# Pre-activation binary convolution block with paired-channel normalization and nine-tap involution

A Trainium2 kernel in raw Bass, and a series of changes to it. Each change is traced through the code, then its result is given.

Each tile holds 128 rows of `x` and is worked in four quarters of nine taps, 36 units a tile. Every engine walks the same counter `g` in `units`, and `COURSE`, `EARLY` and the delays say at which `g` a step of a tile enters that engine's in-order queue. PE does the depthwise, pointwise and tap matmuls, ScalarE the signs and most statistics, VectorE the shuffles and the tap products. Pool adds the product planes in `prod` (VectorE's `pair` adds the ninth product in the quarters that `on_pool` leaves out) and puts each quarter into a slot of `ob`, except that PE and VectorE finish the very last quarter. The sync queue loads `xb` and stores `ob` to `out_t`, and explicit semaphores give every order between engines.

## The inputs

The reference program's inputs, by name, type and shape:

~~~text
x: float32 [32, 64, 56, 56]
L0_conv_dw_weight: float32 [64, 1, 3, 3]
L0_conv_prelu1_a: float32 [64]
L0_conv_bn1_gamma: float32 [64]
L0_conv_bn1_beta: float32 [64]
L0_conv_bn1_mean: float32 [64]
L0_conv_bn1_var: float32 [64]
L0_conv_pw_weight: float32 [64, 64]
L0_conv_prelu2_a: float32 [64]
L0_conv_bn2_gamma: float32 [64]
L0_conv_bn2_beta: float32 [64]
L0_conv_bn2_mean: float32 [64]
L0_conv_bn2_var: float32 [64]
L1_conv_W: float32 [576, 64]
L1_conv_b: float32 [576]
~~~

## The kernel

This version passes the check below. Parts that the changes do not touch are left out, as marked.

~~~python
from contextlib import ExitStack
import concourse.bass as bass
from concourse import mybir
F32 = mybir.dt.float32
BF16 = mybir.dt.bfloat16
FP16 = mybir.dt.float16
U32 = mybir.dt.uint32
ALU = mybir.AluOpType
ACT = mybir.ActivationFunctionType
AX = mybir.AxisListType
P = 128
RING = 4
X_RING = 3
EPS = 1e-5
def preact_involution_kernel(nc, x, dw, a1, gam1, bet1, mu1, var1, pw, a2, gam2, bet2, mu2, var2, W, b, out):
    B, C, H, WD = x.shape
    KK = 9
    NPIX = H * WD
    TILES = B * C // P
    ROWS = 7
    CH = ROWS * WD
    CHUNKS = H // ROWS
    QUARTERS = CHUNKS // 2
    QP = 2 * CH
    QR = 2 * ROWS
    HP, WP = H + 2, WD + 2
    UNITS = QUARTERS * KK
    SLOTS = 3
    JOBS = CHUNKS // 2
    N_GROUP = 2 * NPIX
    BUFS = 3
    PLANES = 9
    PAIR_K = KK - 1
# ... lines 34 to 36 left out
    with ExitStack() as ctx:
        def sb(name, shape, dt):
            return ctx.enter_context(nc.sbuf_tensor(name, shape, dt))
        def sem(name):
            return ctx.enter_context(nc.semaphore(name))
        xb = sb("xb", [P, X_RING, NPIX], F32)
        signs = sb("signs", [P, 2, HP, WP], BF16)
        q = sb("q", [P, 2, HP, WP], F32)
        mirror = sb("mirror", [P, 2, QUARTERS, ROWS, WP], F32)
        unused = sb("unused", [P, NPIX], BF16)
        ab = sb("ab", [P, 2, 2, 2, CH], BF16)
        prod = sb("prod", [P, BUFS, PLANES, QP], F32)
        ob = sb("ob", [P, 2, QP], F32)
        st = sb("st", [P, RING, 29], F32)
        prm_rows = sb("prm_rows", [10, P], F32)
        prm = sb("prm", [P, 10], F32)
        ident = sb("ident", [P, P], FP16)
        ident_bf = sb("ident_bf", [P, P], BF16)
        pw_k = sb("pw_k", [P, P], BF16)
        dw_diag = sb("dw_diag", [P, KK, P], BF16)
        pw_block = sb("pw_block", [P, P], BF16)
        pw_a = sb("pw_a", [P, P], BF16)
        pw_b = sb("pw_b", [P, P], BF16)
        ident_sg = sb("ident_sg", [P, P], BF16)
        pw_a_sg = sb("pw_a_sg", [P, P], BF16)
# ... lines 62 to 69 left out
        RAW = KK * C + C + 2 * KK
        raw = prod[:, 0, 0, 0:RAW]
        LARGE = KK * C + KK
# ... lines 73 to 75 left out
        tap_ps = ctx.enter_context(nc.psum_tensor("tap_ps", [P, SLOTS, 2, 512], F32))
        dw_ps = ctx.enter_context(nc.psum_tensor("dw_ps", [P, 2, 512], F32))
# ... lines 78 to 86 left out
        sums = sb("sums", [P, 2, JOBS], F32)
        scaled = sb("scaled", [P, JOBS], F32)
        squares = sb("squares", [P, JOBS], F32)
        scaled_squares = sb("scaled_squares", [P, JOBS], F32)
        def c_(n):
            return col[:, n:n + 1]
        def two(n):
            return col[:, n:n + 2]
        def p_(n):
            return prm[:, n:n + 1]
        signed_in, rows_in, w_in, prm_turned = sem("signed_in"), sem("rows_in"), sem("w_in"), sem("prm_turned")
        ident_ready, ident32_ready, pads_ready, half_ready = sem("ident_ready"), sem("ident32_ready"), sem("pads_ready"), sem("half_ready")
        rows_too, diag_ready = sem("rows_too"), sem("diag_ready")
        squared = sem("squared")
        x_first, sum0_half, signs_part = sem("x_first"), sem("sum0_half"), sem("signs_part")
        pool_set, dve_set, act_set = sem("pool_set"), sem("dve_set"), sem("act_set")
        var_eps_ready, rs_ready, signs_ready, signs_set = sem("var_eps_ready"), sem("rs_ready"), sem("signs_ready"), sem("signs_set")
        bias_ready, w_turned, pw_turned, k_ready, pwk_ready = sem("bias_ready"), sem("w_turned"), sem("pw_turned"), sem("k_ready"), sem("pwk_ready")
        consts_ready, w_copied = sem("consts_ready"), sem("w_copied")
        x_loaded = [sem(f"x_loaded{i}") for i in range(X_RING)]
        sum0_done, nm0_done, sq0_done, var0_done, r0_done = sem("sum0_done"), sem("nm0_done"), sem("sq0_done"), sem("var0_done"), sem("r0_done")
        signs_done, inv_z_done, ratio_done = sem("signs_done"), sem("inv_z_done"), sem("ratio_done")
        sum1_done, nm1_done, sq1_done, var1_done, r1_done = sem("sum1_done"), sem("nm1_done"), sem("sq1_done"), sem("var1_done"), sem("r1_done")
        shuffled = [sem(f"shuffled_{name}") for name in ("mean0", "var0", "mean1", "var1")]
        pow0_done, pow1_done, r0_step, r1_step = sem("pow0_done"), sem("pow1_done"), sem("r0_step"), sem("r1_step")
# ... lines 112 to 120 left out
        stored = [sem("stored0"), sem("stored1")]
        def wait(eng, s, value):
            if value > 0:
                eng.wait_ge(s, value)
        class Tile:
            def __init__(self, n):
                self.n, self.slot, self.x_slot, self.par = n, n % RING, n % X_RING, n % 2
                self.first, self.last = n == 0, n == TILES - 1
            def count(self, per, plus=0):
                return self.n * per + plus
            def rounds(self, per=16):
                return (self.n // X_RING + 1) * per
        def tiles(place, g, delay=0):
            for n in range(TILES):
                if UNITS * n + EARLY.get(n, {}).get(place, COURSE[place]) + delay == g:
                    yield Tile(n)
        def jobs(g, delay):
            for j in range(JOBS):
                for t in tiles(f"job{j}", g, delay):
                    yield t, j
        def quarters(g, delay):
            qq, rest = divmod(g - delay, KK)
            if not rest and 0 <= qq < TILES * QUARTERS:
                yield Tile(qq // QUARTERS), qq % QUARTERS
        def taps(g):
            if 0 <= g < TILES * UNITS:
                yield Tile(g // UNITS), g % UNITS
        units = range(-2 * UNITS - 4, TILES * UNITS + 2 * UNITS)
        def quarter(t, qq):
            return t.n * QUARTERS + qq
        def dve_sums(t):
            return t.n == 1
        def on_pool(g):
            return g % 2 == 1 and g < (TILES - 1) * QUARTERS
        def pooled(g):
            return sum(on_pool(n) for n in range(g + 1))
        def kept(g):
            return g + 1 - pooled(g)
        def planes(g):
            return [prod[:, g % BUFS, n, :] for n in range(PLANES)]
        def in_ring(t, j):
            return t.first and j % 2 == 1
        def dw_banks(t, j):
            return tap_ps[:, slots["dw", j][0], :, :] if in_ring(t, j) else dw_ps[:, :, :]
# ... lines 165 to 186 left out
        def rows3(ap):
            return ap.rearrange("p (a b) -> p a b", b=WD)
        def once(place, g):
            return PROLOGUE[place] == g
        def row(eng, n, v, landed=rows_in):
            eng.dma_start(prm_rows[n:n + 1, :].rearrange("o (s c) -> o s c", s=2),
                          v.rearrange("(o c) -> o c", o=1).unsqueeze(1).broadcast_to([1, 2, C])).then_inc(landed, 16)
        block = ctx.enter_context(nc.Block())
        @block.sync
        def _(sp):
            row(sp, 4, var1)
            sp.dma_start(dw_raw, dw.rearrange("c a i j -> c (a i j)").unsqueeze(0).broadcast_to([2, C, KK])).then_inc(signed_in, 16)
            sp.dma_start(pw_raw, pw.unsqueeze(0).broadcast_to([2, C, C])).then_inc(signed_in, 16)
            sp.dma_start(xb[:, 0, 0:NPIX // 2], x_t[0, :, 0:NPIX // 2]).then_inc(x_first, 16)
            sp.dma_start(xb[:, 0, NPIX // 2:NPIX], x_t[0, :, NPIX // 2:NPIX]).then_inc(x_loaded[0], 16)
            sp.dma_start(xb[:, 1, :], x_t[1]).then_inc(x_loaded[1], 16)
            sp.dma_start(w_raw.rearrange("p (k i) -> p k i", k=KK),
                         W.rearrange("(c k) i -> c k i", k=KK).unsqueeze(0).broadcast_to([2, C, KK, C])).then_inc(w_in, 16)
            sp.dma_start(b_raw, b.rearrange("(c k) -> c k", k=KK).unsqueeze(0).broadcast_to([2, C, KK])).then_inc(w_in, 16)
            for n in range(2, X_RING):
                sp.dma_start(xb[:, n, :], x_t[n]).then_inc(x_loaded[n], 16)
            def store(t, qq):
                if t.last and qq == QUARTERS - 1:
                    sp.wait_ge(last_summed, 2)
                else:
                    sp.wait_ge(summed, quarter(t, qq) + 1)
                sp.dma_start(out_t[t.n, :, qq * QP:(qq + 1) * QP],
                             ob[:, qq % 2, :]).then_inc(stored[qq % 2], 16)
            def mirror_half(t, half):
                wait(sp, q_done, t.count(2, half + 1))
                for side in range(2):
                    own, other = slice(side * C, side * C + C), slice(P - C - side * C, P - side * C)
                    of_quarters = q[other, t.par, 1:1 + H, :].rearrange("p (q s r) w -> p q s r w", s=2, r=ROWS)
                    sp.dma_start(mirror[own, t.par, 2 * half:2 * half + 2, :, :],
                                 of_quarters[:, 2 * half:2 * half + 2, side, :, :]).then_inc(mirrored[half], 16)
            def load(t):
                sp.wait_ge(q_done, t.count(2, 2 - 2 * X_RING))
                sp.dma_start(xb[:, t.x_slot, :], x_t[t.n]).then_inc(x_loaded[t.x_slot], 16)
            for g in units:
                for t, qq in quarters(g, OUT_DELAY + 1):
                    store(t, qq)
                for half in range(2):
                    for t in tiles(f"q{half}", g, 1):
                        if half == 0:
                            wait(sp, taps_ready, t.count(UNITS, -UNITS))
                        mirror_half(t, half)
                for t in tiles("load", g):
                    if t.n >= X_RING:
                        load(t)
            for s in stored:
                sp.wait_ge(s, 16 * 2 * TILES)
        @block.gpsimd
        def _(pool):
            pool.memset(ident_f32[:], 0.0).then_inc(pool_set, 1)
            pool.memset(ident[:], 0.0).then_inc(pool_set, 1)
            pool.memset(minus_half[:], -0.5).then_inc(pool_set, 1)
            pool.memset(pw_block[:], 0.0).then_inc(half_ready, 1)
            for n, v in ((0, a1), (7, bet2), (8, mu2)):
                row(pool, n, v, rows_too)
            pool.wait_ge(pool_set, 3)
            pool.affine_select(out=ident_f32[:], in_=ident_f32[:], compare_op=ALU.not_equal, fill=1.0, base=0,
                               pattern=[[-1, P]], channel_multiplier=1).then_inc(ident32_ready, 1)
            pool.affine_select(out=ident[:], in_=ident[:], compare_op=ALU.not_equal, fill=1.0, base=0,
# ... lines 250 to 253 left out
            def s_(t, n):
                return st[:, t.slot, n:n + 1]
            def rstd(t, shuf, own, other, var, var_done, power, pow_done):
                wait(pool, shuf, t.count(1, 1))
                pool.tensor_scalar(s_(t, var), s_(t, own), s_(t, other), EPS * N_GROUP, ALU.add, ALU.add).then_inc(var_done, 1)
                wait(pool, var_done, t.count(1, 1))
                pool.tensor_tensor(s_(t, power), s_(t, var), minus_half[:, 0:1], ALU.pow).then_inc(pow_done, 1)
            def rstd0(t):
                rstd(t, shuffled[1], SQ0, SHV0, VAR0, var0_done, RP0, pow0_done)
            def rstd1(t):
                rstd(t, shuffled[3], SQ1, SHV1, VARIANCE1, var1_done, RP1, pow1_done)
            def fold(t, qq):
                g = quarter(t, qq)
                wait(pool, prod_done, KK * g + 6)
                pool.dma_start(prod[:, g % BUFS, 3:6, :], prod[:, g % BUFS, 0:3, :], accum_op=ALU.add,
                               max_dma_last_dim=6 * QP).then_inc(folded[g % BUFS], 16)
            def add67(t, qq):
                g = quarter(t, qq)
                pr = planes(g)
                if on_pool(g):
                    pool.wait_ge(prod_done, KK * g + 8)
                    pool.tensor_tensor(pr[6], pr[6], pr[7], ALU.add).then_inc(summed67_first, 1)
                else:
                    pool.wait_ge(paired, kept(g))
                    pool.tensor_tensor(pr[6], pr[6], pr[7], ALU.add).then_inc(summed67, 1)
            def add68(t, qq):
                g = quarter(t, qq)
                pr = planes(g)
                if on_pool(g):
                    pool.wait_ge(summed67_first, pooled(g))
                    pool.wait_ge(mean_added, pooled(g))
                    pool.tensor_tensor(pr[6], pr[6], pr[8], ALU.add).then_inc(summed67, 1)
            def add45(t, qq):
                g = quarter(t, qq)
                pr = planes(g)
                pool.wait_ge(folded[g % BUFS], 16 * (g // BUFS + 1))
                pool.tensor_tensor(pr[4], pr[4], pr[5], ALU.add).then_inc(summed45, 1)
            def add36(t, qq):
                g = quarter(t, qq)
                pr = planes(g)
                pool.wait_ge(summed67, g + 1)
                pool.tensor_tensor(pr[3], pr[3], pr[6], ALU.add).then_inc(summed36, 1)
            def final(t, qq):
                g = quarter(t, qq)
                pr = planes(g)
                wait(pool, stored[qq % 2], t.count(16 * 2, 16 * (qq // 2)))
                pool.wait_ge(summed45, g + 1)
                pool.wait_ge(summed36, g + 1)
                pool.tensor_tensor(ob[:, qq % 2, :], pr[3], pr[4], ALU.add).then_inc(summed, 1)
            for g in units:
                for what, delay in ((fold, FOLD_DELAY), (add67, ADD67_DELAY), (add68, ADD68_DELAY), (add45, ADD45_DELAY),
                                    (add36, ADD36_DELAY), (final, OUT_DELAY)):
                    for t, qq in quarters(g, delay):
                        if not (t.last and qq == QUARTERS - 1):
                            what(t, qq)
                for t in tiles("rstd0", g):
                    rstd0(t)
                for t in tiles("rstd1", g):
                    rstd1(t)
        @block.tensor
        def _(pe):
            pe.wait_ge(ident32_ready, 1)
            pe.wait_ge(rows_in, 16 * 7)
            pe.wait_ge(rows_too, 16 * 3)
            pe.matmul(tap_ps[:, 0, 0, 0:10], prm_rows[:], ident_f32[0:10, 0:10], start=True, stop=True).then_inc(prm_turned, 1)
            pe.wait_ge(ident_ready, 1)
            pe.wait_ge(signs_ready, 3)
            pe.matmul(tap_ps[:, 2, 0, 0:P], pw_block[:], ident_bf[:], start=True, stop=True)
            pe.matmul(tap_ps[:, 2, 0, P:2 * P], pw_block[:], ident_sg[:], start=True, stop=True).then_inc(pw_turned, 1)
            def turn_w():
                pe.wait_ge(w_in, 16 * 2)
                pe.wait_ge(ab_done, JOBS)
                for k in range(KK):
                    for side in range(2):
                        own = slice(side * C, side * C + C)
                        last = pe.matmul(dw_ps[own, k // 8, (k % 8) * C:(k % 8) * C + C], w_raw[own, k * C:k * C + C],
                                         ident_f32[own, own], start=True, stop=True)
                last.then_inc(w_turned, 1)
            def wait_slot(kind, number):
                before = slots[kind, number][1]
# ... lines 334 to 361 left out
            def add_to_last(k):
                g = TILES * QUARTERS - 1
                pe.wait_ge(ab_done, TILES * JOBS)
                pe.wait_ge(prod_done, KK * g + k + 1)
                for half in range(2):
                    mm = pe.matmul(dw_ps[:, half, 0:CH], ident_f32[:], prod[:, g % BUFS, k, half * CH:half * CH + CH],
                                   start=(k == 0), stop=(k == PAIR_K - 3))
                if k == PAIR_K - 3:
                    mm.then_inc(last_added, 1)
            def depthwise(t, j, taps):
                if t.n < 2 and taps.start == 0:
                    pe.wait_ge(signs_part, j + 1 if t.first else 5 + j // 2)
                    if t.n == 1 and j == 0:
                        pe.wait_ge(w_copied, 1)
# ... lines 376 to 378 left out
                if taps.start == 0:
                    if in_ring(t, j):
                        wait_slot("dw", j)
                    else:
                        wait(pe, ab_done, j - 1 if t.first else t.count(JOBS, j))
                for k in taps:
                    dy, dx = divmod(k, 3)
# ... lines 386 to 410 left out
                mm.then_inc(pw_ready, 1)
            def add_h(t, j):
                slot = slots["job", t.count(JOBS, j)][0]
                pe.wait_ge(relu_done, t.count(JOBS, j + 1))
                for n, pw_n in enumerate((pw_a_sg, pw_b_sg)):
                    for chunk in range(2):
                        own = slice(chunk * C, chunk * C + C)
                        for image in range(2):
                            to = slice(image * C, image * C + C)
                            mm = pe.matmul(tap_ps[to, slot, chunk, 0:CH], pw_n[own, own], ab[own, j % 2, n, image, :],
                                           start=False, stop=(n == 1), skip_group_check=True)
                mm.then_inc(h_ready, 1)
            pe.wait_ge(diag_ready, 1)
            for g in units:
                if once("turn_w", g):
                    turn_w()
                for t, u in taps(g):
                    unit(t, u)
                    if t.last and u in ADD_TO_LAST:
                        for k in ADD_TO_LAST[u]:
                            add_to_last(k)
                for part in range(3):
                    for t, j in jobs(g, part):
                        depthwise(t, j, range(3 * part, 3 * part + 3))
                for t, j in jobs(g, PW_DELAY):
# ... lines 436 to 439 left out
        def _(act):
            def acts(o, i, f, **kw):
                return nc.scalar.activation(o, i, f, **kw)
# ... lines 443 to 445 left out
            act.wait_ge(half_ready, 1)
            acts(dws[:], dw_raw, ACT.Sign).then_inc(act_set, 1)
            acts(pw_block[0:C, 0:C], pw_raw[0:C, :], ACT.Sign)
            acts(pw_block[C:P, C:P], pw_raw[C:P, :], ACT.Sign).then_inc(signs_ready, 1)
            def s_(t, n):
                return st[:, t.slot, n:n + 1]
            junk = [None]
            def junk_free(done, value):
                if junk[0]:
                    act.wait_ge(*junk[0])
                junk[0] = done, value
            def conv_act(t, j):
                act.wait_ge(dw_ready, t.count(JOBS, j + 1))
                wait(act, h_ready, t.count(JOBS, j - 1))
                if t.first and j == 0:
                    act.wait_ge(signs_set, 1)
                banks = dw_banks(t, j)
                acts(ab[:, j % 2, 0, :, :], banks[:, :, 0:CH], ACT.Sign, scale=c_(A_SC), bias=c_(A_BI))
                acts(ab[:, j % 2, 1, :, :], banks[:, :, 0:CH], ACT.Sign, scale=c_(B_SC), bias=c_(B_BI)).then_inc(ab_done, 1)
            def relu_act(t, j):
                slot = slots["job", t.count(JOBS, j)][0]
                act.wait_ge(pw_ready, t.count(JOBS, j + 1))
                bank = tap_ps[:, slot, :, 0:CH]
                acts(bank, bank, ACT.Relu, scale=c_(NEG_D), bias=c_(NEG_DK)).then_inc(relu_done, 1)
            def sum0_first(t):
                for part, ready in ((SUM0, x_first), (SUM0_B, x_loaded[0])):
                    half = slice(part // SUM0_B * NPIX // 2, (part // SUM0_B + 1) * NPIX // 2)
                    act.wait_ge(ready, 16)
                    acts(unused[:, half], xb[:, 0, half], ACT.Copy, scale=-1.0 / N_GROUP, accum_out=s_(t, part)).then_inc(sum0_half, 1)
                act.wait_ge(sum0_half, 2)
                acts(s_(t, SUM0), s_(t, SUM0), ACT.Identity, bias=s_(t, SUM0_B)).then_inc(sum0_done, 1)
                junk[0] = sum0_half, 2
            def sum0(t):
                if t.first:
                    sum0_first(t)
                    return
                act.wait_ge(x_loaded[t.x_slot], t.rounds())
                junk_free(sum0_done, t.count(1, 1))
                acts(unused[:], xb[:, t.x_slot, :], ACT.Copy, scale=-1.0 / N_GROUP, accum_out=s_(t, SUM0)).then_inc(sum0_done, 1)
            def square0(t):
                junk_free(sq0_done, t.count(1, 1))
                acts(unused[:], xb[:, t.x_slot, :], ACT.Square, bias=s_(t, NM0), accum_out=s_(t, SQ0)).then_inc(sq0_done, 1)
            def sum1(t):
                act.wait_ge(x1_done, t.count(JOBS, JOBS))
                wait(act, sum1_done, t.count(1, 0))
                acts(scaled[:], sums[:, t.par, :], ACT.Identity, scale=s_(t, NEG_ZS), bias=s_(t, HALF_B),
                     accum_out=s_(t, SUM1)).then_inc(sum1_done, 1)
            def square1(t):
                act.wait_ge(shuffled[2], t.count(1, 1))
                acts(s_(t, NM1), s_(t, SUM1), ACT.Identity, bias=s_(t, SH1)).then_inc(nm1_done, 1)
                act.wait_ge(nm1_done, t.count(2, 1))
                acts(s_(t, CEN1), s_(t, ZB), ACT.Identity, bias=s_(t, NM1)).then_inc(nm1_done, 1)
                act.wait_ge(nm1_done, t.count(2, 2))
                junk_free(sq1_done, t.count(1, 1))
                acts(unused[:], xb[:, t.x_slot, :], ACT.Square, scale=s_(t, ZS), bias=s_(t, CEN1), accum_out=s_(t, SQ1)).then_inc(sq1_done, 1)
            def signs_second(a, z):
                acts(signs[:, 1, 1 + a:1 + z, 1:1 + WD], rows3(xb[:, 1, :])[:, a:z, :], ACT.Sign,
                     bias=s_(Tile(1), NM0)).then_inc(signs_part, 1)
            def sign0(t):
                if not dve_sums(t):
                    act.wait_ge(shuffled[0], t.count(1, 1))
                    acts(s_(t, NM0), s_(t, SUM0), ACT.Identity, bias=s_(t, SH0)).then_inc(nm0_done, 1)
                act.wait_ge(nm0_done, t.count(1, 1))
                if t.n == 1:
# ... lines 510 to 519 left out
            def scales0(t):
                act.wait_ge(pow0_done, t.count(1, 1))
                if t.first:
                    act.wait_ge(consts_ready, 1)
                acts(s_(t, R0), s_(t, RP0), ACT.Copy, scale=float(N_GROUP) ** 0.5)
                acts(s_(t, ZS), s_(t, RP0), ACT.Copy, scale=float(N_GROUP) ** 0.5, bias=1.0).then_inc(r0_step, 1)
                act.wait_ge(r0_step, t.count(1, 1))
                acts(s_(t, ZB), s_(t, NM0), ACT.Identity, scale=s_(t, R0), bias=c_(Z_BI))
                acts(s_(t, NEG_ZS), s_(t, ZS), ACT.Copy, scale=-1.0 / N_GROUP).then_inc(r0_done, 1)
                act.wait_ge(r0_done, t.count(1, 1))
                acts(s_(t, HALF_B), s_(t, ZB), ACT.Copy, scale=-0.5 / JOBS)
            def q_pass(t):
                if t.first:
                    act.wait_ge(pads_ready, 8)
                    act.wait_ge(bias_ready, 1)
                act.wait_ge(pow1_done, t.count(1, 1))
                acts(s_(t, QS), s_(t, RP1), ACT.Copy, scale=float(N_GROUP) ** 0.5).then_inc(r1_step, 1)
                acts(s_(t, MEAN1), s_(t, NM1), ACT.Copy, scale=-1.0)
                act.wait_ge(r1_step, t.count(1, 1))
                acts(s_(t, QS_ZS), s_(t, QS), ACT.Copy, scale=s_(t, ZS))
                acts(s_(t, QB), s_(t, CEN1), ACT.Copy, scale=s_(t, QS)).then_inc(r1_done, 1)
                act.wait_ge(r1_done, t.count(1, 1))
                wait(act, prod_done, t.count(UNITS, -UNITS))
            def q_half(t, half):
                a, z = half * H // 2, (half + 1) * H // 2
                acts(q[:, t.par, 1 + a:1 + z, 1:1 + WD], rows3(xb[:, t.x_slot, :])[:, a:z, :], ACT.Identity,
                     scale=s_(t, QS_ZS), bias=s_(t, QB)).then_inc(q_done, 1)
            def centre_bias(t):
                act.wait_ge(inverse_done, t.count(1, 1))
                acts(s_(t, B4), s_(t, INV1), ACT.Identity, bias=bias[:, 4:5]).then_inc(b4_done, 1)
            def add_mean(t, qq):
                g = quarter(t, qq)
                if on_pool(g):
                    act.wait_ge(prod_done, KK * (g + 1))
                    acts(prod[:, g % BUFS, 8, :], prod[:, g % BUFS, 8, :], ACT.Identity, bias=s_(t, MEAN1)).then_inc(mean_added, 1)
            for g in units:
                for t, qq in quarters(g, MEAN_DELAY):
# ... lines 557 to 574 left out
        def _(dve):
            v = nc.vector
            steps = [0]
            def then(ins):
                steps[0] += 1
                ins.then_inc(dve_set, 1)
                dve.wait_ge(dve_set, steps[0])
            def s_(t, n):
                return st[:, t.slot, n:n + 1]
            PAIR = [i ^ 1 for i in range(32)]
            def shuffle(t, ready, own, other, shuf):
                wait(dve, ready, t.count(1, 1))
                v.stream_shuffle(s_(t, other), s_(t, own), PAIR).then_inc(shuf, 1)
            def mean0(t):
                shuffle(t, sum0_done, SUM0, SH0, shuffled[0])
            def sum0(t):
                dve.wait_ge(x_loaded[t.x_slot], t.rounds())
                v.tensor_scalar(centred, xb[:, t.x_slot, :], -1.0 / N_GROUP, None, ALU.mult, ALU.add,
                                accum_out=s_(t, SUM0)).then_inc(sum0_done, 1)
            def square_piece(t, n):
                piece = centred[:, n * QP:(n + 1) * QP]
                then(v.tensor_scalar(piece, xb[:, t.x_slot, n * QP:(n + 1) * QP], s_(t, NM0), None, ALU.add))
                v.scalar_tensor_tensor(piece, piece, 1.0, piece, ALU.mult, ALU.mult,
                                       accum_out=squares[:, n:n + 1]).then_inc(squared, 1)
            def square0(t):
                dve.wait_ge(squared, JOBS)
                v.tensor_scalar(scaled_squares[:], squares[:], 1.0, None, ALU.mult, ALU.add,
                                accum_out=s_(t, SQ0)).then_inc(sq0_done, 1)
            def nm0(t):
                dve.wait_ge(shuffled[0], t.count(1, 1))
                v.tensor_scalar(s_(t, NM0), s_(t, SUM0), s_(t, SH0), None, ALU.add).then_inc(nm0_done, 1)
                dve.wait_ge(nm0_done, t.count(1, 1))
            def var0(t):
                shuffle(t, sq0_done, SQ0, SHV0, shuffled[1])
            def mean1(t):
                shuffle(t, sum1_done, SUM1, SH1, shuffled[2])
            def var1(t):
                shuffle(t, sq1_done, SQ1, SHV1, shuffled[3])
            for edge in (signs, q):
                for line in (0, HP - 1):
                    v.memset(edge[:, :, line, :], 0.0).then_inc(pads_ready, 1)
                    v.memset(edge[:, :, 1:HP - 1, line], 0.0).then_inc(pads_ready, 1)
            dve.wait_ge(prm_turned, 1)
            then(v.tensor_copy(prm[:], tap_ps[:, 0, 0, 0:10]))
            v.tensor_scalar(c_(VE1), p_(VAR1), EPS, None, ALU.add)
            v.tensor_scalar(c_(VE2), p_(VAR2), EPS, None, ALU.add).then_inc(var_eps_ready, 1)
            dve.wait_ge(ident_ready, 1)
            then(v.tensor_scalar(c_(SGD), p_(A2), 1.0, -2.0, ALU.is_gt, ALU.mult))
            then(v.tensor_scalar(c_(SGD), c_(SGD), 1.0, None, ALU.add))
            v.tensor_scalar(ident_sg[:], ident[:], c_(SGD), None, ALU.mult).then_inc(signs_ready, 1)
            v.tensor_copy(ident_bf[:], ident[:]).then_inc(signs_ready, 1)
            dve.wait_ge(act_set, 1)
            mean0(Tile(0))
            for k in range(KK):
                last = v.tensor_scalar(dw_diag[:, k, :], ident[:], dws[:, k:k + 1], None, ALU.mult)
            last.then_inc(diag_ready, 1)
            dve.wait_ge(rs_ready, 1)
            for g, be, mu, rs, s, t in ((GAM1, BET1, MU1, RS1, S1, T1), (GAM2, BET2, MU2, RS2, S2, T2)):
                then(v.tensor_tensor(c_(s), p_(g), c_(rs), ALU.mult))
                then(v.tensor_tensor(c_(TMP), c_(s), p_(mu), ALU.mult))
                then(v.tensor_tensor(c_(t), p_(be), c_(TMP), ALU.subtract))
            then(v.tensor_tensor(c_(SA), c_(S1), p_(A1), ALU.mult))
            then(v.tensor_scalar(c_(SG), c_(S1), 0.0, 2.0, ALU.is_ge, ALU.mult))
            then(v.tensor_scalar(c_(SG), c_(SG), -1.0, None, ALU.add))
            then(v.tensor_scalar(c_(NTAU), c_(SA), 0.0, -2.0, ALU.is_ge, ALU.mult))
            then(v.tensor_scalar(c_(NTAU), c_(NTAU), 1.0, None, ALU.add))
            then(v.tensor_tensor(two(A_SC), two(S1), two(SG), ALU.mult))
            then(v.tensor_scalar(two(A_BI), two(SG), c_(T1), None, ALU.mult))
# ... lines 643 to 668 left out
            then(v.tensor_tensor(c_(TMP), c_(NEG_K), c_(S2), ALU.mult))
            v.tensor_tensor(c_(Z_BI), c_(T2), c_(TMP), ALU.add).then_inc(consts_ready, 1)
            dve.wait_ge(consts_ready, 1)
            def copy_w():
                dve.wait_ge(w_turned, 1)
                v.tensor_copy(w_t[:, 0:8, :].rearrange("p k c -> p (k c)"), dw_ps[:, 0, :])
                v.tensor_copy(w_t[:, 8, :], dw_ps[:, 1, 0:C]).then_inc(w_copied, 1)
            def inv_z(t):
                dve.wait_ge(r0_step, t.count(1, 1))
                v.reciprocal(s_(t, INVZ), s_(t, ZS)).then_inc(inv_z_done, 1)
            def ratio(t):
                dve.wait_ge(inv_z_done, t.count(1, 1))
                v.tensor_scalar(s_(t, RATIO), s_(t, INVZ), c_(S2_SG), None, ALU.mult).then_inc(ratio_done, 1)
            def x1_sum(t, j):
                if j == 0:
                    dve.wait_ge(ratio_done, t.count(1, 1))
                dve.wait_ge(h_ready, t.count(JOBS, j + 1))
                xj = xb[:, t.x_slot, j * QP:(j + 1) * QP].rearrange("p (a n) -> p a n", a=2)
                slot = slots["job", t.count(JOBS, j)][0]
                v.scalar_tensor_tensor(xj, tap_ps[:, slot, :, 0:CH], s_(t, RATIO), xj, ALU.mult, ALU.add,
                                       accum_out=sums[:, t.par, j:j + 1]).then_inc(x1_done, 1)
            def centre_bias(t):
                wait(dve, r1_step, t.count(1, 1))
                v.reciprocal(s_(t, INV1), s_(t, QS)).then_inc(inverse_done, 1)
            def product(t, u):
# ... lines 694 to 700 left out
                if k == 0:
                    wait(dve, folded[g % BUFS], 16 * (g // BUFS))
                if k == 3:
                    wait(dve, summed, g - BUFS + 1)
                dve.wait_ge(taps_ready, t.count(UNITS, u + 1))
                r = qq * QR + dy
                psum = tap_ps[:, slots["tap", t.count(UNITS, u)][0], :, 0:CH]
                place = psum if k == PAIR_K and not on_pool(g) else prod[:, g % BUFS, k, :].rearrange("p (j n) -> p j n", j=2)
                v.scalar_tensor_tensor(
                    place.rearrange("p j (a b) -> p j a b", b=WD),
                    psum.rearrange("p j (a b) -> p j a b", b=WD),
                    s_(t, B4) if k == 4 else bias[:, k:k + 1],
                    q[:, t.par, r:r + QR, dx:dx + WD].rearrange("p (j a) b -> p j a b", j=2),
                    ALU.add, ALU.mult).then_inc(prod_done, 1)
            def pair(t, qq):
                g = quarter(t, qq)
                if on_pool(g):
                    return
                dve.wait_ge(prod_done, KK * (g + 1))
                into = prod[:, g % BUFS, 7, :].rearrange("p (j n) -> p j n", j=2)
                v.scalar_tensor_tensor(into, tap_ps[:, slots["tap", KK * g + PAIR_K][0], :, 0:CH], s_(t, MEAN1), into,
                                       ALU.add, ALU.add).then_inc(paired, 1)
            def last_quarter(t):
                ob_n, g = (QUARTERS - 1) % 2, quarter(t, QUARTERS - 1)
                two_banks = dw_ps[:, :, 0:CH]
                six, seven = (prod[:, g % BUFS, k, :].rearrange("p (j n) -> p j n", j=2) for k in (6, 7))
                dve.wait_ge(last_added, 1)
                v.scalar_tensor_tensor(two_banks, two_banks, 0.0, six, ALU.add, ALU.add).then_inc(last_summed, 1)
                dve.wait_ge(last_summed, 1)
                dve.wait_ge(paired, kept(g))
                dve.wait_ge(stored[ob_n], t.count(16 * 2, 16))
                v.scalar_tensor_tensor(ob[:, ob_n, :].rearrange("p (j n) -> p j n", j=2), two_banks, 0.0, seven,
                                       ALU.add, ALU.add).then_inc(last_summed, 1)
            for g in units:
                if once("bias", g):
                    dve.wait_ge(w_in, 16 * 2)
                    v.tensor_copy(bias[:], b_raw).then_inc(bias_ready, 1)
                if once("copy_w", g):
                    copy_w()
                for t, j in jobs(g, X1_DELAY):
                    x1_sum(t, j)
                for n in range(JOBS):
                    if once(f"square_{n}", g):
# ... lines 744 to 754 left out
                    for t in tiles(place, g):
                        if not (dve_sums(t) and what is mean0):
                            what(t)
            last_quarter(Tile(TILES - 1))
COURSE = {
    'load': -115,
 'sum0': -74,
 'mean0': -73,
 'sign0': -71,
 'square0': -67,
 'var0': -63,
 'rstd0': -62,
 'scales0': -61,
 'inv_z': -57,
 'ratio': -55,
 'job0': -53,
 'job1': -46,
 'job2': -32,
 'job3': -25,
 'sum1': -16,
 'mean1': -16,
 'square1': -14,
 'var1': -11,
 'rstd1': -12,
 'q0': -11,
 'q1': -9,
 'inverse': -9,
}
EARLY = {
    0: {'sum0': -70,
     'mean0': -100,
     'sign0': -68,
     'square0': -67,
     'var0': -66,
     'rstd0': -66,
     'scales0': -62,
     'inv_z': -60,
     'ratio': -60,
     'job0': -65,
     'job1': -64,
     'job2': -59,
     'job3': -56,
     'sum1': -48,
     'mean1': -48,
     'square1': -47,
     'var1': -45,
     'rstd1': -49,
     'q0': -44,
     'q1': -44,
     'inverse': -44},
 1: {'sum0': -101,
     'mean0': -100,
     'sign0': -84,
     'square0': -82,
     'var0': -82,
     'rstd0': -82,
     'scales0': -78,
     'inv_z': -33,
     'ratio': -30,
     'job0': -35,
     'job1': -29,
     'job2': -24,
     'job3': -18,
     'sum1': -10,
     'mean1': -10,
     'square1': -9,
     'var1': -8,
     'rstd1': -8,
     'q0': -8,
     'q1': -7,
     'inverse': -5},
 2: {'sum0': -60,
     'mean0': -59,
     'sign0': -58,
     'square0': -54,
     'var0': -52,
     'rstd0': -51,
     'scales0': -50,
     'inv_z': -46,
     'ratio': -45,
     'job0': -42,
     'job1': -37,
     'job2': -31,
     'job3': -24},
}
PROLOGUE = {
    'bias': -50,
 'turn_w': -46,
 'copy_w': -45,
 'signs_rest': -43,
 'square_0': -56,
 'square_1': -53,
 'square_2': -50,
 'square_3': -47,
}
AB_DELAY = 2
RELU_DELAY = 6
ADD_TO_LAST = {30: (0,), 31: (1,), 32: (2,), 35: (3, 4, 5)}
PW_DELAY = 5
ADD_H_DELAY = 7
X1_DELAY = 8
FOLD_DELAY = 6
ADD67_DELAY = 12
ADD68_DELAY = 15
MEAN_DELAY = 11
ADD45_DELAY = 17
ADD36_DELAY = 20
OUT_DELAY = 25
_INS = ["x", "L0_conv_dw_weight", "L0_conv_prelu1_a", "L0_conv_bn1_gamma", "L0_conv_bn1_beta", "L0_conv_bn1_mean",
        "L0_conv_bn1_var", "L0_conv_pw_weight", "L0_conv_prelu2_a", "L0_conv_bn2_gamma", "L0_conv_bn2_beta",
        "L0_conv_bn2_mean", "L0_conv_bn2_var", "L1_conv_W", "L1_conv_b"]
def kernel(**inputs):
    import numpy as _np
    import concourse.bacc as _bacc
    from concourse import mybir as _mybir
    from concourse.bass_utils import run_bass_kernel_spmd as _run
    nc = _bacc.Bacc("TRN2", target_bir_lowering=False, num_devices=1)
    arrays, args = {}, []
    for name in _INS:
        a = _np.ascontiguousarray(inputs[name])
        arrays[f"in_{name}_dram"] = a
        args.append(nc.dram_tensor(f"in_{name}_dram", a.shape, _mybir.dt.from_np(a.dtype), kind="ExternalInput").ap())
    shape = inputs["x"].shape
    args.append(nc.dram_tensor("out_0_dram", shape, _mybir.dt.from_np(_np.dtype("float32")), kind="ExternalOutput").ap())
# ... lines 879 to 882 left out
~~~

## The check

Each version is built for the chip and then run in the instruction-level simulator with its race detector on. The run must end, and the outputs must be finite and agree with the reference within bounds. A version can fail by a data race (a PSUM bank conflict among them), a semaphore race, a deadlock, NaN or inf, wrong values, a read of memory that it has not written, or a refusal by the build. The simulator fills memory that was never written with NaN and refuses most reads of bytes that still belong to an earlier tile.

## Change 1, to the kernel above

~~~diff
--- before.py
+++ after.py
@@ -233,8 +233,8 @@
                 for t in tiles("load", g):
                     if t.n >= X_RING:
                         load(t)
-            for s in stored:
-                sp.wait_ge(s, 16 * 2 * TILES)
+            sp.wait_ge(stored[0], 16 * TILES)
+            sp.wait_ge(stored[1], 16 * (TILES + 1))
         @block.gpsimd
         def _(pool):
             pool.memset(ident_f32[:], 0.0).then_inc(pool_set, 1)
~~~

The change replaces the sync queue's closing waits of 16 * 2 * TILES on both `stored` semaphores with 16 * TILES on `stored[0]` and 16 * (TILES + 1) on `stored[1]`. Two things are to be checked: whether each closing threshold equals all the increments that `store` issues on that semaphore, and whether every DMA from `ob` into `out_t` has landed when the sync queue ends.

`store` runs for all four quarters of every tile and adds 16 to `stored[qq % 2]`. Quarters 0 and 2 count on `stored[0]`, quarters 1 and 3 on `stored[1]`, so each semaphore gains 32 a tile and ends at 32 * TILES. The prologue loads `x_t[2]`, so TILES is at least 3, and both 16 * TILES and 16 * (TILES + 1) lie below that total.

The rest would have to be awaited elsewhere. In the last tile `final` waits on `stored[0]` for 32 * (TILES - 1) + 16 at quarter 2, and `last_quarter` waits for the same value on `stored[1]`. Each stops one DMA short: quarter 2's store on `stored[0]` and quarter 3's on `stored[1]` are awaited by no engine.

The Trainium skill's page "DMA: Bandwidth & Descriptors" says that only the full 16 means the data has landed. The sync queue can thus end with two DMAs from `ob` still in flight, and the final increment of each semaphore is ordered before nothing: a semaphore race at the program's end.

Verdict: it fails with a semaphore race.

Result: the version failed with a semaphore race.

~~~text
SemaphoreRace: The program ends on core 0 but no engine of the core is ordered after these semaphore increments. Wait for each on core 0 before the program ends (a plain Pool drain also waits for Pool's own DMAs):
  semaphore $177 stored0: SP (I-322) (incremented it to 512)
  semaphore $178 stored1: SP (I-324) (incremented it to 512)
~~~

## Change 2, to the kernel above

~~~diff
--- before.py
+++ after.py
@@ -728,7 +728,7 @@
                 v.scalar_tensor_tensor(two_banks, two_banks, 0.0, six, ALU.add, ALU.add).then_inc(last_summed, 1)
                 dve.wait_ge(last_summed, 1)
                 dve.wait_ge(paired, kept(g))
-                dve.wait_ge(stored[ob_n], t.count(16 * 2, 16))
+                dve.wait_ge(stored[1], t.count(16))
                 v.scalar_tensor_tensor(ob[:, ob_n, :].rearrange("p (j n) -> p j n", j=2), two_banks, 0.0, seven,
                                        ALU.add, ALU.add).then_inc(last_summed, 1)
             for g in units:
~~~

The change makes `last_quarter` wait for `t.count(16)` on `stored[1]`, where it waited for `t.count(16 * 2, 16)` on `stored[ob_n]`. Two things are to be checked: whether the new value on `stored[1]` implies that every earlier DMA reading `ob[:, ob_n, :]` has finished before it is overwritten, and whether that value identifies completed stores given how many increments each tile adds.

`ob_n` is `(QUARTERS - 1) % 2`, which is 1 with four quarters, so the semaphore is unchanged and only the value differs. Slot 1 of `ob` is read by the stores of quarters 1 and 3. The last such reader before `last_quarter` writes the slot is quarter 1 of the last tile, and its DMA takes `stored[1]` from 32 * (TILES - 1) to 32 * (TILES - 1) + 16. The new wait asks for 16 * (TILES - 1), which does not include that DMA.

Each tile adds 32, so 16 * (TILES - 1) names a store about halfway through the tiles. VectorE's strongest other link is the wait on `summed` in `product`, up to `g - BUFS + 1`. For the last quarter that is 4 * TILES - 3, reached by `final` of the last tile's quarter 0. Pool's latest `stored[1]` wait in front of it is 32 * (TILES - 2) + 16.

Neither reaches the required count. The `scalar_tensor_tensor` into `ob[:, ob_n, :]` can overwrite slot 1 while the DMA of quarter 1 still reads it: a data race on `ob`.

Verdict: it fails with a data race.

Result: the version failed with a data race.

~~~text
RaceCondition: Single-core race (core 0)
WRITE(ob) without proper synchronization with prior op READ(ob) that updates stored1 to 496, but this WRITE only waited on stored1 >= 464. The prior op is SDMA packets on HWDGE queue of SP (qSPDynamicHW) engines 0,1,2,3,4,5,6,7,8,9,10,11,12,13,14,15 (#147 on engine 0).
Prior Instruction I-320 :  SP DMACopy wait:S[summed]>=62 out=[dt.float32@out_0_dram_set+6021904:[[3136, 128], [1, 784]]] in=[dt.float32@ob_set+784:[[1568, 128], [1, 784]]] queue=qSPDynamicHW mode=Copy oob_is_err=True cce_op=AluOpType.bypass single_packet=False ant_dge_precooked=True  update:S[stored1]+=16
[cut]
~~~

## Change 3, to the kernel above

~~~diff
--- before.py
+++ after.py
@@ -96,7 +96,7 @@
             return prm[:, n:n + 1]
         signed_in, rows_in, w_in, prm_turned = sem("signed_in"), sem("rows_in"), sem("w_in"), sem("prm_turned")
         ident_ready, ident32_ready, pads_ready, half_ready = sem("ident_ready"), sem("ident32_ready"), sem("pads_ready"), sem("half_ready")
-        rows_too, diag_ready = sem("rows_too"), sem("diag_ready")
+        rows_too = sem("rows_too")
         squared = sem("squared")
         x_first, sum0_half, signs_part = sem("x_first"), sem("sum0_half"), sem("signs_part")
         pool_set, dve_set, act_set = sem("pool_set"), sem("dve_set"), sem("act_set")
@@ -420,7 +420,6 @@
                             mm = pe.matmul(tap_ps[to, slot, chunk, 0:CH], pw_n[own, own], ab[own, j % 2, n, image, :],
                                            start=False, stop=(n == 1), skip_group_check=True)
                 mm.then_inc(h_ready, 1)
-            pe.wait_ge(diag_ready, 1)
             for g in units:
                 if once("turn_w", g):
                     turn_w()
@@ -626,8 +625,7 @@
             dve.wait_ge(act_set, 1)
             mean0(Tile(0))
             for k in range(KK):
-                last = v.tensor_scalar(dw_diag[:, k, :], ident[:], dws[:, k:k + 1], None, ALU.mult)
-            last.then_inc(diag_ready, 1)
+                v.tensor_scalar(dw_diag[:, k, :], ident[:], dws[:, k:k + 1], None, ALU.mult)
             dve.wait_ge(rs_ready, 1)
             for g, be, mu, rs, s, t in ((GAM1, BET1, MU1, RS1, S1, T1), (GAM2, BET2, MU2, RS2, S2, T2)):
                 then(v.tensor_tensor(c_(s), p_(g), c_(rs), ALU.mult))
@@ -764,7 +762,7 @@
  'square0': -67,
  'var0': -63,
  'rstd0': -62,
- 'scales0': -61,
+ 'scales0': -58,
  'inv_z': -57,
  'ratio': -55,
  'job0': -53,
@@ -776,7 +774,7 @@
  'square1': -14,
  'var1': -11,
  'rstd1': -12,
- 'q0': -11,
+ 'q0': -10,
  'q1': -9,
  'inverse': -9,
 }
@@ -784,14 +782,14 @@
     0: {'sum0': -70,
      'mean0': -100,
      'sign0': -68,
-     'square0': -67,
+     'square0': -64,
      'var0': -66,
      'rstd0': -66,
      'scales0': -62,
-     'inv_z': -60,
-     'ratio': -60,
+     'inv_z': -61,
+     'ratio': -61,
      'job0': -65,
-     'job1': -64,
+     'job1': -62,
      'job2': -59,
      'job3': -56,
      'sum1': -48,
@@ -802,15 +800,15 @@
      'q0': -44,
      'q1': -44,
      'inverse': -44},
- 1: {'sum0': -101,
-     'mean0': -100,
-     'sign0': -84,
-     'square0': -82,
-     'var0': -82,
-     'rstd0': -82,
+ 1: {'sum0': -96,
+     'mean0': -95,
+     'sign0': -79,
+     'square0': -80,
+     'var0': -80,
+     'rstd0': -80,
      'scales0': -78,
      'inv_z': -33,
-     'ratio': -30,
+     'ratio': -33,
      'job0': -35,
      'job1': -29,
      'job2': -24,
@@ -825,27 +823,20 @@
      'inverse': -5},
  2: {'sum0': -60,
      'mean0': -59,
-     'sign0': -58,
+     'sign0': -56,
      'square0': -54,
      'var0': -52,
      'rstd0': -51,
      'scales0': -50,
      'inv_z': -46,
      'ratio': -45,
-     'job0': -42,
-     'job1': -37,
-     'job2': -31,
-     'job3': -24},
+     'job0': -43,
+     'job1': -38,
+     'job2': -33,
+     'job3': -28},
 }
 PROLOGUE = {
-    'bias': -50,
- 'turn_w': -46,
- 'copy_w': -45,
- 'signs_rest': -43,
- 'square_0': -56,
- 'square_1': -53,
- 'square_2': -50,
- 'square_3': -47,
+    "bias": -50, "turn_w": -46, "copy_w": -45, "signs_rest": -43, "square_0": -56, "square_1": -53, "square_2": -50, "square_3": -47,
 }
 AB_DELAY = 2
 RELU_DELAY = 6
@@ -856,7 +847,7 @@
 FOLD_DELAY = 6
 ADD67_DELAY = 12
 ADD68_DELAY = 15
-MEAN_DELAY = 11
+MEAN_DELAY = 9
 ADD45_DELAY = 17
 ADD36_DELAY = 20
 OUT_DELAY = 25
~~~

The change removes `diag_ready` with its wait and increment, leaves the `dw_diag` loop after `mean0(Tile(0))`, and shifts entries of `COURSE` and `EARLY` and `MEAN_DELAY`. Two things are to be checked: whether some remaining wait orders all `dw_diag` writes before the first `depthwise` matmul reads them, and whether the shifted places leave every in-order queue free of circular waits.

The nine `v.tensor_scalar(dw_diag[:, k, :], ...)` writes now carry no `then_inc`, so only another VectorE increment could vouch for them. `mean0(Tile(0))` stands in front of the loop. Its `stream_shuffle` raises `shuffled[0]`, which lets `sign0` pass `act.wait_ge(shuffled[0], t.count(1, 1))`; the signs raise `signs_part`, and the first `depthwise` waits for `signs_part` at 1. This chain vouches for the shuffle and what VectorE issued ahead of it. All nine writes come behind the shuffle, so the first matmul can read `dw_diag` before plane 0 is written.

Tile 0 keeps `sum0`, `sign0` and `job0` at -70, -68 and -65. What moved lies later: tile 0's `square0` at -64, `job1` at -62, `inv_z` and `ratio` at -61, tile 1's places from `sum0` at 36 - 96 = -60 on, places of tile 2 and after, and `MEAN_DELAY`, which counts from `g` = 0. No shifted place precedes the first `depthwise` on PE, so none can block the way there.

PE thus reaches its first read of `dw_diag` with no order against the writes: a data race.

Verdict: it fails with a data race.

Result: the version failed with a data race.

~~~text
RaceCondition: Single-core race (core 0)
READ(dw_diag) without proper synchronization with prior op WRITE(dw_diag) which is DVE instruction #17, but this READ is only synchronized with DVE instructions through #16.
Prior Instruction I-9011 : DVE TensorScalarPtr out=[dt.bfloat16@dw_diag_set:[[1152, 128], [1, 128]]] in=[dt.float16@ident_set:[[128, 128], [1, 128]], dt.float32@dws_set:[[9, 128], [1, 1]]] op0=AluOpType.mult reverse0=False op1=AluOpType.bypass reverse1=False apply_transpose=False is_tensor_scalar_addr=False is_scalar_tensor_tensor=False is_tensor_tensor_scan=False negate_second_output=False 
[cut]
~~~

## Change 4, to the kernel above

~~~diff
--- before.py
+++ after.py
@@ -46,7 +46,7 @@
         unused = sb("unused", [P, NPIX], BF16)
         ab = sb("ab", [P, 2, 2, 2, CH], BF16)
         prod = sb("prod", [P, BUFS, PLANES, QP], F32)
-        ob = sb("ob", [P, 2, QP], F32)
+        ob = sb("ob", [P, QUARTERS, QP], F32)
         st = sb("st", [P, RING, 29], F32)
         prm_rows = sb("prm_rows", [10, P], F32)
         prm = sb("prm", [P, 10], F32)
@@ -206,12 +206,16 @@
             for n in range(2, X_RING):
                 sp.dma_start(xb[:, n, :], x_t[n]).then_inc(x_loaded[n], 16)
             def store(t, qq):
+                alone = t.last and qq >= 2
+                if not alone and qq % 2 == 0:
+                    return
                 if t.last and qq == QUARTERS - 1:
                     sp.wait_ge(last_summed, 2)
                 else:
                     sp.wait_ge(summed, quarter(t, qq) + 1)
-                sp.dma_start(out_t[t.n, :, qq * QP:(qq + 1) * QP],
-                             ob[:, qq % 2, :]).then_inc(stored[qq % 2], 16)
+                first = qq if alone else qq - 1
+                sp.dma_start(out_t[t.n, :, first * QP:(qq + 1) * QP].rearrange("p (q n) -> p q n", n=QP),
+                             ob[:, first:qq + 1, :]).then_inc(stored[qq // 2], 16)
             def mirror_half(t, half):
                 wait(sp, q_done, t.count(2, half + 1))
                 for side in range(2):
@@ -233,8 +237,8 @@
                 for t in tiles("load", g):
                     if t.n >= X_RING:
                         load(t)
-            for s in stored:
-                sp.wait_ge(s, 16 * 2 * TILES)
+            sp.wait_ge(stored[0], 16 * TILES)
+            sp.wait_ge(stored[1], 16 * (TILES + 1))
         @block.gpsimd
         def _(pool):
             pool.memset(ident_f32[:], 0.0).then_inc(pool_set, 1)
@@ -296,10 +300,10 @@
             def final(t, qq):
                 g = quarter(t, qq)
                 pr = planes(g)
-                wait(pool, stored[qq % 2], t.count(16 * 2, 16 * (qq // 2)))
+                wait(pool, stored[qq // 2], t.count(16))
                 pool.wait_ge(summed45, g + 1)
                 pool.wait_ge(summed36, g + 1)
-                pool.tensor_tensor(ob[:, qq % 2, :], pr[3], pr[4], ALU.add).then_inc(summed, 1)
+                pool.tensor_tensor(ob[:, qq, :], pr[3], pr[4], ALU.add).then_inc(summed, 1)
             for g in units:
                 for what, delay in ((fold, FOLD_DELAY), (add67, ADD67_DELAY), (add68, ADD68_DELAY), (add45, ADD45_DELAY),
                                     (add36, ADD36_DELAY), (final, OUT_DELAY)):
@@ -728,7 +732,7 @@
                 v.scalar_tensor_tensor(two_banks, two_banks, 0.0, six, ALU.add, ALU.add).then_inc(last_summed, 1)
                 dve.wait_ge(last_summed, 1)
                 dve.wait_ge(paired, kept(g))
-                dve.wait_ge(stored[ob_n], t.count(16 * 2, 16))
+                dve.wait_ge(stored[1], t.count(16))
                 v.scalar_tensor_tensor(ob[:, ob_n, :].rearrange("p (j n) -> p j n", j=2), two_banks, 0.0, seven,
                                        ALU.add, ALU.add).then_inc(last_summed, 1)
             for g in units:
~~~

The change gives `ob` one slot per quarter, stores quarters in pairs except the last tile's final two, and recounts the waits on `stored`. Two things are to be checked: whether the `ob` slot that `last_quarter` writes is the one the final `store` reads, and whether each wait on `stored` covers the DMAs that last read the slots being rewritten.

`last_quarter` still computes `ob_n` as `(QUARTERS - 1) % 2`, which is 1, and writes `ob[:, 1, :]`. The final `store` has `alone` true and `first` equal to 3, and reads `ob[:, 3:4, :]`. Writer and reader use different slots.

`final` waits for `t.count(16)` on `stored[qq // 2]`: the pair DMA on `stored[0]` reads slots 0 and 1, the one on `stored[1]` slots 2 and 3, one each per earlier tile, so Pool's rewrites are covered. `last_quarter` waits for 16 * (TILES - 1) on `stored[1]`, which covers the earlier tiles' reads of slots 2 and 3. The slot it writes is read by the last tile's `store` at quarter 1, `ob[:, 0:2, :]`, counted on `stored[0]` up to 16 * TILES. VectorE waits for no such value. The `summed` wait in `product` reaches `final` of the last tile's quarter 0, which vouches only for `stored[0]` at 16 * (TILES - 1).

The write to slot 1 therefore races with that DMA's read of `ob`. The stale slot 3 would also give wrong output, but it is read later, after `last_summed` reaches 2.

Verdict: it fails with a data race.

Result: the version failed with a data race.

~~~text
RaceCondition: Single-core race (core 0)
WRITE(ob) without proper synchronization with prior op READ(ob) that updates stored0 to 256, but this WRITE only waited on stored0 >= 240. The prior op is SDMA packets on HWDGE queue of SP (qSPDynamicHW) engines 0,1,2,3,4,5,6,7,8,9,10,11,12,13,14,15 (#116 on engine 0).
Prior Instruction I-258 :  SP DMACopy wait:S[summed]>=62 out=[dt.float32@out_0_dram_set+6021120:[[3136, 128], [1, 1568]]] in=[dt.float32@ob_set:[[3136, 128], [1, 1568]]] queue=qSPDynamicHW mode=Copy oob_is_err=True cce_op=AluOpType.bypass single_packet=False ant_dge_precooked=True  update:S[stored0]+=16
[cut]
~~~

## Change 5, to the kernel above

~~~diff
--- before.py
+++ after.py
@@ -96,7 +96,7 @@
             return prm[:, n:n + 1]
         signed_in, rows_in, w_in, prm_turned = sem("signed_in"), sem("rows_in"), sem("w_in"), sem("prm_turned")
         ident_ready, ident32_ready, pads_ready, half_ready = sem("ident_ready"), sem("ident32_ready"), sem("pads_ready"), sem("half_ready")
-        rows_too, diag_ready = sem("rows_too"), sem("diag_ready")
+        rows_too = sem("rows_too")
         squared = sem("squared")
         x_first, sum0_half, signs_part = sem("x_first"), sem("sum0_half"), sem("signs_part")
         pool_set, dve_set, act_set = sem("pool_set"), sem("dve_set"), sem("act_set")
@@ -420,7 +420,6 @@
                             mm = pe.matmul(tap_ps[to, slot, chunk, 0:CH], pw_n[own, own], ab[own, j % 2, n, image, :],
                                            start=False, stop=(n == 1), skip_group_check=True)
                 mm.then_inc(h_ready, 1)
-            pe.wait_ge(diag_ready, 1)
             for g in units:
                 if once("turn_w", g):
                     turn_w()
@@ -624,10 +623,9 @@
             v.tensor_scalar(ident_sg[:], ident[:], c_(SGD), None, ALU.mult).then_inc(signs_ready, 1)
             v.tensor_copy(ident_bf[:], ident[:]).then_inc(signs_ready, 1)
             dve.wait_ge(act_set, 1)
+            for k in range(KK):
+                v.tensor_scalar(dw_diag[:, k, :], ident[:], dws[:, k:k + 1], None, ALU.mult)
             mean0(Tile(0))
-            for k in range(KK):
-                last = v.tensor_scalar(dw_diag[:, k, :], ident[:], dws[:, k:k + 1], None, ALU.mult)
-            last.then_inc(diag_ready, 1)
             dve.wait_ge(rs_ready, 1)
             for g, be, mu, rs, s, t in ((GAM1, BET1, MU1, RS1, S1, T1), (GAM2, BET2, MU2, RS2, S2, T2)):
                 then(v.tensor_tensor(c_(s), p_(g), c_(rs), ALU.mult))
@@ -764,7 +762,7 @@
  'square0': -67,
  'var0': -63,
  'rstd0': -62,
- 'scales0': -61,
+ 'scales0': -58,
  'inv_z': -57,
  'ratio': -55,
  'job0': -53,
@@ -776,7 +774,7 @@
  'square1': -14,
  'var1': -11,
  'rstd1': -12,
- 'q0': -11,
+ 'q0': -10,
  'q1': -9,
  'inverse': -9,
 }
@@ -784,14 +782,14 @@
     0: {'sum0': -70,
      'mean0': -100,
      'sign0': -68,
-     'square0': -67,
+     'square0': -64,
      'var0': -66,
      'rstd0': -66,
      'scales0': -62,
-     'inv_z': -60,
-     'ratio': -60,
+     'inv_z': -61,
+     'ratio': -61,
      'job0': -65,
-     'job1': -64,
+     'job1': -62,
      'job2': -59,
      'job3': -56,
      'sum1': -48,
@@ -802,15 +800,15 @@
      'q0': -44,
      'q1': -44,
      'inverse': -44},
- 1: {'sum0': -101,
-     'mean0': -100,
-     'sign0': -84,
-     'square0': -82,
-     'var0': -82,
-     'rstd0': -82,
+ 1: {'sum0': -96,
+     'mean0': -95,
+     'sign0': -79,
+     'square0': -80,
+     'var0': -80,
+     'rstd0': -80,
      'scales0': -78,
      'inv_z': -33,
-     'ratio': -30,
+     'ratio': -33,
      'job0': -35,
      'job1': -29,
      'job2': -24,
@@ -825,7 +823,7 @@
      'inverse': -5},
  2: {'sum0': -60,
      'mean0': -59,
-     'sign0': -58,
+     'sign0': -56,
      'square0': -54,
      'var0': -52,
      'rstd0': -51,
~~~

The change removes `diag_ready`, moves the `dw_diag` loop ahead of `mean0(Tile(0))`, and shifts several entries of `COURSE` and `EARLY`. Two things are to be checked: whether the chain from `shuffled[0]` through `sign0` and `signs_part` orders every `dw_diag` write before the first `depthwise` matmul, and whether the shifted places leave the in-order queues free of circular waits.

The nine `dw_diag` writes now stand on VectorE's queue ahead of the `stream_shuffle` of `mean0(Tile(0))`. The Trainium skill's page "PSUM — Partial Sum Buffer" calls that queue strict FIFO and says an attached increment fires on completion, so `shuffled[0]` at 1 stands behind all nine, as `diag_ready` on the ninth write stood behind the other eight. `sign0` waits for it, and the first `depthwise` waits for `signs_part` at 1; later taps follow on PE's queue. The order holds without `diag_ready`.

For tile 0, ScalarE runs `sign0` at -68, `square0` at -64, `conv_act` at -63, `scales0` at -62. VectorE's `var0` at -66 waits for `square0`, which needs no later VectorE work; `inv_z` and `ratio` at -61 follow `scales0`. The third `conv_act`, at -57, needs `add_h` at -58, which needs the relu at -59.

Tile 1 has `sum0` at -60, `square_3` at -47, `square0`, `var0` and `rstd0` at -44, `sign0` at -43, `scales0` at -42. Tile 2's `sign0` at 16 lies between 13 and 18. In `COURSE`, `scales0` at -58 precedes `inv_z` at -57, and `q0` at -10 follows `var1` at -11. A shifted producer stands ahead of its waiters or, as with tile 0's `square0`, needs nothing that is queued behind them, so no circle forms.

Verdict: it passes the check.

Result: the version passed the check.

## Change 6, to the kernel above

~~~diff
--- before.py
+++ after.py
@@ -46,7 +46,7 @@
         unused = sb("unused", [P, NPIX], BF16)
         ab = sb("ab", [P, 2, 2, 2, CH], BF16)
         prod = sb("prod", [P, BUFS, PLANES, QP], F32)
-        ob = sb("ob", [P, 2, QP], F32)
+        ob = sb("ob", [P, QUARTERS, QP], F32)
         st = sb("st", [P, RING, 29], F32)
         prm_rows = sb("prm_rows", [10, P], F32)
         prm = sb("prm", [P, 10], F32)
@@ -206,6 +206,9 @@
             for n in range(2, X_RING):
                 sp.dma_start(xb[:, n, :], x_t[n]).then_inc(x_loaded[n], 16)
             def store(t, qq):
+                alone = t.last and qq >= 2
+                if not alone and qq % 2 == 0:
+                    return
                 if t.last and qq == QUARTERS - 1:
                     sp.wait_ge(last_summed, 2)
                 else:
@@ -233,8 +236,8 @@
                 for t in tiles("load", g):
                     if t.n >= X_RING:
                         load(t)
-            for s in stored:
-                sp.wait_ge(s, 16 * 2 * TILES)
+            sp.wait_ge(stored[0], 16 * TILES)
+            sp.wait_ge(stored[1], 16 * (TILES + 1))
         @block.gpsimd
         def _(pool):
             pool.memset(ident_f32[:], 0.0).then_inc(pool_set, 1)
@@ -296,10 +299,10 @@
             def final(t, qq):
                 g = quarter(t, qq)
                 pr = planes(g)
-                wait(pool, stored[qq % 2], t.count(16 * 2, 16 * (qq // 2)))
+                wait(pool, stored[qq // 2], t.count(16))
                 pool.wait_ge(summed45, g + 1)
                 pool.wait_ge(summed36, g + 1)
-                pool.tensor_tensor(ob[:, qq % 2, :], pr[3], pr[4], ALU.add).then_inc(summed, 1)
+                pool.tensor_tensor(ob[:, qq, :], pr[3], pr[4], ALU.add).then_inc(summed, 1)
             for g in units:
                 for what, delay in ((fold, FOLD_DELAY), (add67, ADD67_DELAY), (add68, ADD68_DELAY), (add45, ADD45_DELAY),
                                     (add36, ADD36_DELAY), (final, OUT_DELAY)):
@@ -721,14 +724,14 @@
                 v.scalar_tensor_tensor(into, tap_ps[:, slots["tap", KK * g + PAIR_K][0], :, 0:CH], s_(t, MEAN1), into,
                                        ALU.add, ALU.add).then_inc(paired, 1)
             def last_quarter(t):
-                ob_n, g = (QUARTERS - 1) % 2, quarter(t, QUARTERS - 1)
+                ob_n, g = QUARTERS - 1, quarter(t, QUARTERS - 1)
                 two_banks = dw_ps[:, :, 0:CH]
                 six, seven = (prod[:, g % BUFS, k, :].rearrange("p (j n) -> p j n", j=2) for k in (6, 7))
                 dve.wait_ge(last_added, 1)
                 v.scalar_tensor_tensor(two_banks, two_banks, 0.0, six, ALU.add, ALU.add).then_inc(last_summed, 1)
                 dve.wait_ge(last_summed, 1)
                 dve.wait_ge(paired, kept(g))
-                dve.wait_ge(stored[ob_n], t.count(16 * 2, 16))
+                dve.wait_ge(stored[1], t.count(16))
                 v.scalar_tensor_tensor(ob[:, ob_n, :].rearrange("p (j n) -> p j n", j=2), two_banks, 0.0, seven,
                                        ALU.add, ALU.add).then_inc(last_summed, 1)
             for g in units:
~~~

The change gives `ob` a slot per quarter, makes `store` skip even quarters except quarter 2 of the last tile, and recounts the `stored` waits, leaving the store's DMA as printed. Two things are to be checked: whether the DMAs in `store` read the `ob` slots that `final` and `last_quarter` fill and cover all of `out_t`, and whether increments on `stored[0]` and `stored[1]` satisfy every wait.

`final` now fills `ob[:, qq, :]` and `last_quarter` fills slot 3, while the DMA in `store` still reads `ob[:, qq % 2, :]` and writes one quarter of `out_t`. In every tile but the last, quarters 0 and 2 return early, so half of each such tile in `out_t` is never written, and quarter 3 is taken from slot 1. The output would be wrong if the program reached its end.

The increments still go to `stored[qq % 2]`. Outside the last tile only quarters 1 and 3 are issued, and both count on `stored[1]`. `stored[0]` gains 16 once, at quarter 2 of the last tile.

`final` for quarter 0 of tile 1 waits for `t.count(16)`, which is 16, on `stored[0]`. Pool stops there with `summed` at 4. The one DMA that would raise `stored[0]` waits for `summed` at 4 * (TILES - 1) + 3, which Pool must supply from behind the blocked `final`. The sync queue parks earlier, at tile 1's quarter 1, on `summed` at 6. VectorE stops at quarter 7, tap 3, on `summed` at 5. The circle is closed before any output is compared: a deadlock.

Verdict: it deadlocks.

Result: the version deadlocked.

~~~text
DeadlockException: Deadlock detected!
simulate(): machine quiescent with 41 timeline(s) still parked — deadlock:
  core 0 I-2416: parked on DeviceAcquire { device: Engine { engine: PE, component: WAIT_STAGE }, role: OTHER, parts: DeviceParts { mask: 65535, mode: 0 } }
  core 0 I-2416: parked on SemWait { wait: SyncWait { sync_type: semaphore, id: 166, ant_name: Some("prod_done"), wait_mode: sem_ge_imm, wait_value: Some(67), wait_reg: None }, receive_overhead_ns: 29 }
  core 0 I-2417: parked on DeviceAcquire { device: Engine { engine: PE, component: WAIT_STAGE }, role: OTHER, parts: DeviceParts { mask: 65535, mode: 0 } }
  core 0 I-2418: parked on DeviceAcquire { device: Engine { engine: PE, component: WAIT_STAGE }, role: OTHER, parts: DeviceParts { mask: 65535, mode: 0 } }
[cut]
~~~
